# A change to a kernel

A Trainium2 kernel in raw Bass. Each change is traced through the code before it is run; then its result is given, and at the end why.

## The inputs

From the reference program:

~~~python
kernel_name = 'mk_flamingo_gated_d2_seqx_r4_f7d096'
~~~

The reference program's inputs, by name, type and shape:

~~~text
x: float32 [1, 2048, 256]
ctx_2048: float32 [1, 1601, 512]
mask_BxS2_if0: int32 [1, 1601]
mask_BxS2_ik0: int32 [1, 1601]
g_xattn: float32 [2]
g_ffn: float32 [2]
L0_xattn_W_in: float32 [256, 256]
L0_xattn_b_in: float32 [256]
L0_xattn_g_res: float32 [256]
L0_xattn_g_init: float32 [512]
L0_ffn_router_w: float32 [256, 8]
L0_ffn_router_b: float32 [8]
L0_ffn_w1: float32 [8, 256, 2048]
L0_ffn_w2: float32 [8, 1024, 256]
L1_xattn_b: float32 [1]
L1_ffn_rw1: float32 [256, 1024]
L1_ffn_rb1: float32 [1024]
L1_ffn_rw2: float32 [1024, 8]
L1_ffn_rb2: float32 [8]
L1_ffn_w1: float32 [8, 256, 1024]
L1_ffn_b1: float32 [8, 1024]
L1_ffn_w2: float32 [8, 1024, 256]
L1_ffn_b2: float32 [8, 256]
~~~

## The kernel

This version passes the check below. Parts that the changes do not touch are left out, as marked.

~~~python
from contextlib import ExitStack
import numpy as np
import concourse.bass as bass
from concourse import mybir
F32 = mybir.dt.float32
F32R = mybir.dt.float32r
I32 = mybir.dt.int32
U32 = mybir.dt.uint32
BF16 = mybir.dt.bfloat16
ALU = mybir.AluOpType
ACT = mybir.ActivationFunctionType
AX = mybir.AxisListType
P = 128
D = 256
T = 2048
NC = T // P
S2 = 1601
NK = 13
REM = S2 - 12 * P
E = 8
FF = 1024
NT0 = T // P + E - 1
NT1 = 2 * T // P + E - 1
EPS = 1e-5
MASKED = -1e30
BEYOND = -3e38
C_ID, C_L, C_L2, C_U, C_ONE = 0, 128, 256, 384, 512
C_SEG, C_IO8, C_IOT, C_TP, C_SEG16 = 640, 896, 904, 944, 960
C_PAD, C_LAST, C_UI, C_I128 = 1088, 1089, 1090, 1218
C_SEL = 1346
C_N = 1354
SMN = 3080
def constants():
    c = np.zeros((P, C_N), np.float32)
    dt = -np.log(-np.expm1(-0.001))
    a = np.exp(-dt)
    j = np.arange(P)
    gap = (j[None, :] - j[:, None]).astype(np.float64)
    c[:, C_ID:C_ID + P] = np.eye(P)
    c[:, C_L:C_L + P] = np.where(gap >= 0, np.power(a, np.maximum(gap, 0)), 0.0)
    c[:, C_L2:C_L2 + P] = np.power(a, np.minimum(gap + P, 60.0))
    c[:, C_U:C_U + P] = gap > 0
    c[:, C_ONE:C_ONE + P] = 1.0
    seg = np.ones((E, 32), np.float32)
    seg[:, 0] = 0.0
    c[:, C_SEG:C_SEG + E * 32] = seg.reshape(-1)
    c[:, C_SEG16:C_SEG16 + E * 16] = seg[:, :16].reshape(-1)
    c[:, C_IO8:C_IO8 + E] = np.arange(E)
    c[:, C_IOT:C_IOT + 40] = np.arange(40)
    c[:, C_TP:C_TP + NC] = np.arange(NC)[None, :] * P + j[:, None] + 1
    c[REM:, C_PAD] = BEYOND
    c[P - 1, C_LAST] = 1.0
    c[:, C_UI:C_UI + P] = gap >= 0
    c[:, C_I128:C_I128 + P] = j[None, :]
    c[:, C_SEL:C_SEL + E] = j[:, None] % 32 == np.arange(E)[None, :]
    return c
class Chain:
    def __init__(self, sem):
        self.sem, self.n = sem, 0
    def step(self, e, made):
        self.n += 1
        made.then_inc(self.sem, 1)
        e.wait_ge(self.sem, self.n)
def build(nc, cst, x, ctx_2048, plen, kmask, g_xattn, g_ffn, W_in, b_in, g_res, g_init, rw0, rb0, w01, w02,
          att_b, rw1, rb1, rw2, rb2, w11, w12, b12, out):
    es = ExitStack()
    with es:
        def sb(name, shape, dt=F32):
            return es.enter_context(nc.sbuf_tensor(name, shape, dt))[:, :]
        def sem(name):
            return es.enter_context(nc.semaphore(name))
        X = sb("X", [P, NC * D]).rearrange("p (c d) -> p c d", d=D)
        WS = [sb(f"WS{i}", [P, 6144]) for i in range(2)]
        KS = sb("KS", [P, E * NK * P], F32R).rearrange("p (h k) -> p h k", h=E)
        V = sb("V", [P, NK * D]).rearrange("p (c d) -> p c d", d=D)
        Z0 = sb("Z0", [P, 4096])
        Z1 = sb("Z1", [P, 4096])
        QS = [sb(f"QS{i}", [P, 2048], F32R).rearrange("p (h q) -> p h q", h=4) for i in range(2)]
        AK = [sb(f"AK{i}", [P, 1024], F32R).rearrange("p (h c) -> p h c", h=8) for i in range(2)]
        AU = [sb(f"AU{i}", [P, 512], F32R).rearrange("p (h c) -> p h c", h=4) for i in range(2)]
        MBH = sb("MBH", [P, 2 * NK], F32R)
        CT = sb("CT", [P, C_N])
        SM = sb("SM", [P, SMN])
        SI = sb("SI", [P, 168], I32)
        CK = Z1[:, 0:NK * D].rearrange("p (c d) -> p c d", d=D)
        PQ = es.enter_context(nc.psum_tensor("PQ", [P, 2048], F32))[:, :]
        PB = [PQ[:, 512 * i:512 * i + 512] for i in range(4)]
        PB += [es.enter_context(nc.psum_tensor(f"PB{i}", [P, 512], F32))[:, :] for i in range(4, 8)]
        def scratch(name, rows):
            return nc.dram_tensor(name, [rows, D], F32, kind="Internal").ap()
        dep_d, xn0, xn1, yd = (scratch(n, r) for n, r in (
            ("dep_d", NK * P), ("xn0", P + T), ("xn1", P + T), ("yd", P + T)))
        at = [0]
        def sm(n):
            at[0] += n
            assert at[0] <= SMN, at[0]
            return SM[:, at[0] - n:at[0]]
        ident, ones = CT[:, C_ID:C_ID + P], CT[:, C_ONE:C_ONE + P]
        gates, tg, attb, gres = sm(4), sm(4), sm(1), sm(2)
        rw0s, rb0s, rb1s, rb2s = sm(16), sm(8), sm(8), sm(8)
        ssk, ssv, rs, mb = sm(NK), sm(NK), sm(NK), sm(NK)
        st6, mv, rst, rst2, nh = sm(NC * 6), sm(NC * 2), sm(NC), sm(NC), sm(16)
        flag = sm(4)
        lg, la, OH = sm(NC * E), sm(NC * E), sm(2 * NC * E)
        inc, rk = sm(2 * NC * E), sm(2 * NC * E)
        m1, m2, pr, tt, pos = sm(NC), sm(NC), sm(2 * NC), sm(NC), sm(2 * NC)
        nti, bi, bas, far = sm(E), sm(E), sm(E), sm(E)
        tile, lane, tabp, row = sm(2 * NC), sm(2 * NC), sm(40), sm(2 * NC)
        mxx, sc7 = sm(40), sm(280)
        VW = V.rearrange("p c d -> p (c d)")
        KSW = KS.rearrange("p h k -> p (h k)")
        prh, prl = KSW[:, 8192:8192 + 2 * NC], sm(2 * NC)
        plugi, posi, eidi, ntii, mski = SI[:, 0:16], SI[:, 16:48], SI[:, 48:88], SI[:, 88:96], SI[:, 96:109]
        tabi = SI[:, 128:168]
        leni, poi, poh = SI[:, 109:122], SI[:, 56:69], SI[:, 69:82]
        lenf, vv, hi, lo = sm(NK), sm(NK), sm(NK), sm(NK)
        hst, cn, wrp = sm(NC), sm(NC), sm(4)
        hoh = sm(NK * NC).rearrange("p (j c) -> p j c", c=NC)
        LOH = Z0[:, 2304:2304 + NK * P].rearrange("p (j q) -> p j q", q=P)
        iota128 = CT[:, C_I128:C_I128 + P]
        Win = Z0[:, 0:512].rearrange("p (k n) -> p k n", k=2)
        gIB, bIB = Z0[:, 512:768], Z0[:, 768:1024]
        U3 = [Z0[:, 1024 + 256 * i:1280 + 256 * i] for i in range(3)]
        DR = [Z0[:, 1792 + 256 * i:2048 + 256 * i] for i in range(2)]
        zero = Z1[:, 3584:3840]
        HIN = [WS[1][:, 256 * i:256 * i + 256] for i in range(4)]
        HT = [WS[1][:, 1024 + 256 * i:1280 + 256 * i] for i in range(4)]
        DG = [WS[1][:, 2048 + 256 * i:2304 + 256 * i] for i in range(NC)]
        XN, XT = HIN, HT
        FXL = [Z0[:, 256 * i:256 * i + 256] for i in range(2)] + [Z1[:, 3328:3584], Z1[:, 3840:4096]]
        FXT = [Z0[:, 512 + 256 * i:768 + 256 * i] for i in range(2)]
        FS = [Z0[:, 1024 + 512 * i:1536 + 512 * i] for i in range(4)]
        FY = [Z0[:, 3072 + 256 * i:3328 + 256 * i] for i in range(2)]
        B2 = X.rearrange("p c d -> p (c d)")[:, 0:E * D]
        RW1 = Z0[:, 0:2048].rearrange("p (k n) -> p k n", k=2)
        QT = [Z0[:, 2048 + 128 * i:2176 + 128 * i] for i in range(2)]
        REC, OT = Z0[:, 2304:2816], Z0[:, 2816:3328]
        MP = [Z0[:, 3328 + 16 * i:3344 + 16 * i] for i in range(2)]
        MX = Z0[:, 3360:3364]
        RT = Z0[:, 3368:3384]
        GR0 = [WS[1][:, 2048 + 256 * i:2304 + 256 * i] for i in range(NC)]
        PT = [Z1[:, 512 * i:512 * i + 512] for i in range(8)]
        PT += [WS[0][:, 2048 + 512 * i:2560 + 512 * i] for i in range(8)]
        ACC = [WS[i][:, 0:2048] for i in range(2)]
        PIECE = 402
        XR = [WS[1][:, 5120 + 256 * i:5376 + 256 * i] for i in range(4)]
        XG = [WS[1][:, o:o + 1024].rearrange("p (k q) -> p k q", k=2) for o in (2048, 3072, 4096, 0)]
        HR = [Z1[:, 512 * i:512 * i + 512] for i in range(8)]
        RW2 = VW[:, 2560:2816].rearrange("p (f e) -> p f e", e=32)
        LT = Z0[:, 2048:2560]
        mean = mv.rearrange("p (c s) -> p c s", s=2)[:, :, 0]
        var = mv.rearrange("p (c s) -> p c s", s=2)[:, :, 1]
        d_plen, d_cst, d_ck, d_v, d_first, d_small = (sem(n) for n in ("d_plen", "d_cst", "d_ck", "d_v", "d_first", "d_small"))
        d_x = [sem(f"d_x{g}") for g in range(4)]
        d_zero = [sem("d_zero0"), sem("d_zero1")]
        d_dep = [sem(f"d_dep{i}") for i in range(2)]
        d_dg = [sem(f"d_dg{i}") for i in range(4)]
        d_xn = [[sem(f"d_xn{l}{i}") for i in range(4)] for l in range(2)]
        d_up = [[sem(f"d_up{l}{i}") for i in range(2)] for l in range(2)]
        d_down = [[sem(f"d_down{l}{i}") for i in range(2)] for l in range(2)]
        d_bias = sem("d_bias")
        d_xl = [[sem(f"d_xl{l}{i}") for i in range(4)] for l in range(2)]
        d_y = [[sem(f"d_y{l}{i}") for i in range(2)] for l in range(2)]
        d_yd = [sem(f"d_yd{g}") for g in range(4)]
        d_rw1, d_rw2, d_res = sem("d_rw1"), sem("d_rw2"), sem("d_res")
        v_pad, p_set, a_tg = sem("v_pad"), sem("p_set"), sem("a_tg")
        v_len, t_plg, v_loh, v_hst, v_cn, v_plug = (sem(n) for n in ("v_len", "t_plg", "v_loh", "v_hst", "v_cn", "v_plug"))
        a_ss, v_pw, p_pw = sem("a_ss"), sem("v_pw"), sem("p_pw")
        v_u, t_dep, v_dep, v_win = sem("v_u"), sem("t_dep"), sem("v_dep"), sem("v_win")
        v_hin, t_hin, a_ht, t_h, v_h0, v_x1 = (sem(n) for n in ("v_hin", "t_hin", "a_ht", "t_h", "v_h0", "v_x1"))
        v_xn, t_xn, a_xt, t_lg = sem("v_xn"), sem("t_xn"), sem("a_xt"), sem("t_lg")
        v_la, a_ex, v_oh, t_rank, v_slot, t_tab, v_tab, v_eid = (
            [sem(f"{n}{l}") for l in range(2)] for n in ("v_la", "a_ex", "v_oh", "t_rank", "v_slot", "t_tab", "v_tab", "v_eid"))
        v_flag, t_flag, v_mbh, v_ka, t_ka = (sem(n) for n in ("v_flag", "t_flag", "v_mbh", "v_ka", "t_ka"))
        t_tr, a_tr, t_up, t_down, v_y = (
            [sem(f"{n}{l}") for l in range(2)] for n in ("t_tr", "a_tr", "t_up", "t_down", "v_y"))
        a_silu, v_h, a_h = sem("a_silu"), sem("v_h"), sem("a_h")
        v_x2, v_qn, p_q, t_q, a_q, t_pc, v_pc, v_m, t_m, a_m = (
            sem(n) for n in ("v_x2", "v_qn", "p_q", "t_q", "a_q", "t_pc", "v_pc", "v_m", "t_m", "a_m"))
        t_s, a_p, p_acc, t_v, a_ot, a_rec, t_rec, v_rt, t_ot, v_ot, v_x3 = (
            sem(n) for n in ("t_s", "a_p", "p_acc", "t_v", "a_ot", "a_rec", "t_rec", "v_rt", "t_ot", "v_ot", "v_x3"))
        t_xr, v_xr, v_xg, t_hr, a_hr, t_lm, v_lt, t_lt = (
            sem(n) for n in ("t_xr", "v_xr", "v_xg", "t_hr", "a_hr", "t_lm", "v_lt", "t_lt"))
        vc = Chain(sem("v_own"))
        pc = Chain(sem("p_own"))
        def slot_table(l):
            n, cc = (NT0, NT1)[l] + 1, NC * (1 + l)
            lanes = KSW[:, 0:cc * P].rearrange("p (q n) -> p q n", n=P)
            hot = WS[1][:, 4096:4096 + cc * n].rearrange("p (q t) -> p q t", t=n)
            vals = KSW[:, 4096:4096 + 3 * cc * n].rearrange("p (q s t) -> p q s t", s=3, t=n)
            return lanes, hot, vals
        bank_of = {}
        def landed(i, slots):
            return 16 * (i // slots + 1)
        def val_done(n, kc, hh):
            before = 80 * n + 4 * kc + 4 * max(0, (kc - 1) // 2)
            return before + hh + (5 if kc and kc % 2 == 0 else 1)
        def acc_done(n, kc, hh):
            return 24 * n + 4 * (max(kc, 1) // 2) + hh + 1
        def on_pool(kc):
            return kc == 0 or kc % 2 == 1
        def interleaved(maxima, scores, values, attended, turned_out, into_x, prepared):
            side = iter(())
            for step in range(8 * NK + 1):
                n, kc = divmod(step, NK)
                if kc == 0:
                    side = maxima(n + 1) if n < 7 else iter(())
                    next(side, None)
                left = (5, 5, 6)[kc % 3] if kc < NK - 1 else 0
                if n < 8:
                    for hh in range(4):
                        scores(n, kc, hh)
                        if kc:
                            next(side, None)
                        if kc in (2, 3) and n:
                            into_x(n - 1, 4 * (kc - 2) + hh)
                    for _ in range(left - (4 if kc else 0)):
                        next(side, None)
                    if n == 7 and kc:
                        prepared(kc - 1)
                if step:
                    m, j = divmod(step - 1, NK)
                    values(m, j)
                    if j == NK - 1:
                        attended(m)
                if kc == 1 and n and n < 8:
                    turned_out(n - 1)
        mixed = [("x", c) for c in range(4)]
        for c in range(NK):
            mixed += [("dep", c)] + ([("x", 4 + c // 2)] if c % 2 else [])
        mixed += [("x", c) for c in range(10, NC)]
        block = es.enter_context(nc.Block())
        @block.tensor
        def _(e):
            def turned(ring, key, ins, done):
                b = ring["banks"][ring["n"] % len(ring["banks"])]
                ring["n"] += 1
                bank_of[key] = b
                if ring["free"].get(b):
                    e.wait_ge(*ring["free"][b])
                ring["free"][b] = done
                for i, v in enumerate(ins):
                    t = e.transpose(PB[b][:, i * P:i * P + P], v, ident)
                return t
            e.wait_ge(v_len, 1)
            e.wait_ge(d_cst, 16)
            e.matmul(PB[0][:, 0:NK], CT[:, C_UI:C_UI + P], lenf, start=True, stop=True)
            e.matmul(PB[1][:, 0:NK], ones, lenf, start=True, stop=True)
            e.matmul(PB[2][:, 0:1], ones[0:1, :], lenf[0:1, 0:1], start=True, stop=True).then_inc(t_plg, 1)
            e.wait_ge(v_loh, 1)
            for j in range(NK):
                t = e.matmul(PB[3][:, 0:NC], LOH[:, j, :], hoh[:, j, :], start=j == 0, stop=j == NK - 1)
            t.then_inc(t_plg, 1)
            e.wait_ge(v_hst, 1)
            e.matmul(PB[0][:, 0:NC], CT[:, C_UI:C_UI + P], hst, start=True, stop=True)
            e.matmul(PB[1][:, 0:NC], ones, hst, start=True, stop=True).then_inc(t_plg, 1)
            def turn_h(c):
                e.wait_ge(v_hin, c + 1)
                if c >= 2:
                    e.wait_ge(a_ht, c - 1)
                e.transpose(PB[4 + c % 2][:, 0:P], HIN[c % 4][:, 0:P], ident)
                e.transpose(PB[4 + c % 2][:, P:2 * P], HIN[c % 4][:, P:2 * P], ident).then_inc(t_hin, 1)
            def project(b):
                e.wait_ge(a_ht, b + 1)
                if b == 0:
                    e.wait_ge(v_win, 2)
                if b >= 2:
                    e.wait_ge(v_h0, b - 1)
                e.matmul(PB[6 + b % 2][:, 0:D], HT[b % 4][:, 0:P], Win[:, 0, :], start=True, stop=False)
                e.matmul(PB[6 + b % 2][:, 0:D], HT[b % 4][:, P:2 * P], Win[:, 1, :], start=False,
                         stop=True).then_inc(t_h, 1)
            def depool(c):
                bank = PB[2 + c % 2][:, 0:D]
                e.wait_ge(v_u, c + 1)
                if c == 0:
                    e.wait_ge(v_cn, 1)
                if c >= 2:
                    e.wait_ge(v_dep, c - 1)
                t = e.matmul(bank, CT[:, C_L:C_L + P], U3[c % 3], start=True, stop=c == 0)
                if c:
                    t = e.matmul(bank, CT[:, C_L2:C_L2 + P], U3[(c - 1) % 3], start=False, stop=True)
                t.then_inc(t_dep, 1)
            for kind, c in mixed:
                if kind == "dep":
                    depool(c)
                else:
                    turn_h(c)
                    if c:
                        project(c - 1)
                    if c == NC - 1:
                        project(c)
            for c in range(NC + 1):
                if c < NC:
                    e.wait_ge(v_xn, c + 1)
                    if c >= 2:
                        e.wait_ge(a_xt, c - 1)
                    e.transpose(PB[4 + c % 2][:, 0:P], XN[c % 4][:, 0:P], ident)
                    e.transpose(PB[4 + c % 2][:, P:2 * P], XN[c % 4][:, P:2 * P], ident).then_inc(t_xn, 1)
                b = c - 1
                if 0 <= b < NC:
                    e.wait_ge(a_xt, b + 1)
                    if b == 0:
                        e.wait_ge(v_h0, NC)
                        e.wait_ge(d_small, 96)
                    e.matmul(PB[6][:, b * E:b * E + E], XT[b % 4][:, 0:P], rw0s[:, 0:E], start=True, stop=False)
                    e.matmul(PB[6][:, b * E:b * E + E], XT[b % 4][:, P:2 * P], rw0s[:, E:2 * E], start=False,
                             stop=True).then_inc(t_lg, 1)
            def ranks(l):
                n = E * NC * (1 + l)
                e.wait_ge(v_oh[l], 1 + l)
                e.matmul(PB[4][:, 0:n], CT[:, C_U:C_U + P], OH[:, 0:n], start=True, stop=True)
                e.matmul(PB[5][:, 0:n], ones, OH[:, 0:n], start=True, stop=True).then_inc(t_rank[l], 1)
            def tables(l):
                nt, cc = (NT0, NT1)[l], NC * (1 + l)
                lanes, _, vals = slot_table(l)
                for q in range(cc):
                    if q % 8 == 0:
                        e.wait_ge(v_slot[l], q // 8 + 1)
                    t = e.matmul(PB[6][:, 0:3 * nt + 3], lanes[:, q, :], vals[:, q, :, :].rearrange("p s t -> p (s t)"),
                                 start=q == 0, stop=q == cc - 1)
                t.then_inc(t_tab[l], 1)
            ranks(0)
            tables(0)
            e.wait_ge(v_flag, 1)
            e.matmul(PB[4][0:1, 0:P], flag[:, 0:1], ident, start=True, stop=True).then_inc(t_flag, 1)
            e.wait_ge(v_flag, 2)
            e.matmul(PB[4][:, 0:1], CT[0:1, C_ONE:C_ONE + P], flag[0:1, 1:2], start=True, stop=True).then_inc(t_flag, 1)
            def experts(l, nt, ring, extra):
                up_n = 2 * FF if l == 0 else FF
                def turn_x(i):
                    e.wait_ge(d_xl[l][i % 4], landed(i, 4))
                    turned(ring, ("x", l, i), [FXL[i % 4][:, k * P:k * P + P] for k in range(2)],
                           (a_tr[l], ring["n"] + 1)).then_inc(t_tr[l], 1)
                    bank_of["xt", l, i] = ring["n"]
                def up(c):
                    i, n = divmod(c, 2)
                    w = WS[i % 2][:, 0:2 * up_n].rearrange("p (k n) -> p k n", k=2)
                    if n == 0:
                        e.wait_ge(a_tr[l], bank_of["xt", l, i])
                        e.wait_ge(d_up[l][i % 2], landed(i, 2))
                    if l == 0 and c >= 2:
                        e.wait_ge(v_h, c - 1)
                    if l == 1 and c >= 4:
                        e.wait_ge(a_h, c - 3)
                    for part in range(2 - l):
                        bank = PB[2 * (c % 2) + part] if l == 0 else PB[c % 4]
                        for j in range(4):
                            o = part * FF + (4 * n + j) * P
                            for k in range(2):
                                t = e.matmul(bank[:, j * P:j * P + P], w[:, k, o:o + P], FXT[i % 2][:, k * P:k * P + P],
                                             start=k == 0, stop=k == 1)
                        t.then_inc(t_up[l], 1)
                def down(c):
                    i, n = divmod(c, 2)
                    w = WS[i % 2][:, 4096:6144].rearrange("p (c n) -> p c n", c=8)
                    y = PB[6 + i % 2][:, 0:D]
                    e.wait_ge((v_h, a_h)[l], c + 1)
                    if n == 0:
                        e.wait_ge(d_down[l][i % 2], landed(i, 2))
                        if i == 0:
                            e.wait_ge(v_tab[l], 2)
                        if i >= 2:
                            e.wait_ge(v_y[l], i - 1)
                    for j in range(4):
                        t = e.matmul(y, FS[c % 4][:, j * P:j * P + P], w[:, 4 * n + j, :],
                                     start=n == 0 and j == 0, stop=n == 1 and j == 3)
                    t.then_inc(t_down[l], 1)
                turn_x(0)
                for c in range(2 * nt + 1):
                    if c < 2 * nt:
                        up(c)
                    if c % 2 == 0 and c // 2 + 1 < nt:
                        turn_x(c // 2 + 1)
                    if c >= 1:
                        down(c - 1)
                    extra(c)
            ring0 = {"banks": (4, 5), "n": 0, "free": {4: (v_flag, 3), 5: (v_flag, 3)}}
            def keys(c):
                if c % 2 == 0 and 1 <= c // 2 <= NK:
                    k = c // 2 - 1
                    e.wait_ge(v_ka, k + 1)
                    for f in range(2):
                        t = turned(ring0, ("k", k, f), [AK[k % 2][:, 4 * f + h, :].bitcast(F32) for h in range(4)],
                                   (a_tr[0], ring0["n"] + 1))
                        t.then_inc(t_tr[0], 1)
                        bank_of["kt", k, f] = ring0["n"]
            experts(0, NT0, ring0, keys)
            ring = {"banks": (4, 5, 3), "n": 0, "free": dict(ring0["free"])}
            def maxima(n):
                hf = n % 2
                q = QS[n % 2]
                def turn_q(t4):
                    j = 4 * n + t4
                    e.wait_ge(p_q, j + 1)
                    turned(ring, ("q", j), [AK[j % 2][:, h, :].bitcast(F32) for h in range(4)],
                           (a_q, j + 1)).then_inc(t_q, 1)
                def turn_m(t4):
                    j = 4 * n + t4
                    e.wait_ge(v_m, j + 1)
                    turned(ring, ("m", j), [AU[j % 2][:, h, :].bitcast(F32) for h in range(4)],
                           (a_m, j + 1)).then_inc(t_m, 1)
                turn_q(0)
                yield
                for t4 in range(4):
                    e.wait_ge(a_q, 4 * n + t4 + 1)
                    for i in range(16):
                        h, s = divmod(i, 4)
                        r = 16 * (4 * n + t4) + i
                        b = ring["banks"][ring["n"] % 3]
                        ring["n"] += 1
                        bank_of["pc", r] = b
                        if ring["free"].get(b):
                            e.wait_ge(*ring["free"][b])
                        ring["free"][b] = (v_pc, r + 1)
                        e.matmul(PB[b][:, 0:PIECE], q[:, h, t4 * P:t4 * P + P],
                                 KS[:, 4 * hf + h, s * PIECE:(s + 1) * PIECE], start=True,
                                 stop=True).then_inc(t_pc, 1)
                        if i == 6 and t4 < 3:
                            turn_q(t4 + 1)
                        if i == 8 and t4:
                            turn_m(t4 - 1)
                        yield
                turn_m(3)
            def scores(n, kc, hh):
                g = 52 * n + 4 * kc + hh
                if kc == 0 and hh == 0:
                    e.wait_ge(a_m, 4 * n + 4)
                if g >= 3:
                    e.wait_ge(a_p, g - 2)
                e.matmul(PB[g % 3], KS[:, 4 * (n % 2) + hh, kc * P:kc * P + P], QS[n % 2][:, hh, :],
                         start=True, stop=True).then_inc(t_s, 1)
            def summed(n, kc, start, stop, src):
                for hh in range(4):
                    e.matmul(PB[7][32 * hh:32 * hh + 32, :], ones[:, 0:32], src(hh), start=start, stop=stop,
                             tile_position=(0, 32 * hh)).then_inc(t_v, 1)
            def values(n, kc):
                hf = n % 2
                g = 52 * n + 4 * kc
                e.wait_ge(a_p, g + 4)
                if kc == 0 and n:
                    e.wait_ge(a_ot, n)
                for hh in range(4):
                    e.matmul(PB[6][32 * hh:32 * hh + 32, :], V[:, kc, (4 * hf + hh) * 32:(4 * hf + hh) * 32 + 32],
                             PT[(g + hh) % 16], start=kc == 0, stop=kc == NK - 1,
                             tile_position=(0, 32 * hh)).then_inc(t_v, 1)
                if not on_pool(kc):
                    if kc == 2 and n:
                        e.wait_ge(v_rt, n)
                    summed(n, kc, kc == 2, False, lambda hh: PT[(g + hh) % 16])
                if kc == NK - 1:
                    e.wait_ge(p_acc, acc_done(n, NK - 2, 3))
                    summed(n, kc, False, True, lambda hh: ACC[n % 2][:, 512 * hh:512 * hh + 512])
            def turned_out(n):
                e.wait_ge(a_rec, n + 1)
                for j in range(4):
                    t = e.transpose(PB[7][:, j * P:j * P + P], REC[:, j * P:j * P + P], ident)
                t.then_inc(t_rec, 1)
                e.wait_ge(a_ot, n + 1)
                turned(ring, ("o", n), [OT[:, j * P:j * P + P] for j in range(4)], (v_ot, n + 1)).then_inc(t_ot, 1)
            for _ in maxima(0):
                pass
            def prepared(c):
                e.wait_ge(v_xr, c + 1)
                turned(ring, ("xr", c), [XR[c % 4][:, k * P:k * P + P] for k in range(2)],
                       (v_xg, c + 1)).then_inc(t_xr, 1)
            interleaved(maxima, scores, values, lambda n: None, turned_out, lambda n, part: None, prepared)
            def hidden(m):
                g, f = divmod(m, 8)
                if f == 0:
                    e.wait_ge(v_xg, 4 * g + 4)
                if m == 0:
                    e.wait_ge(d_rw1, 16)
                    e.wait_ge(a_p, 416)
                if m >= 3:
                    e.wait_ge(a_hr, m - 2)
                for k in range(2):
                    t = e.matmul(PB[m % 3], RW1[:, k, f * P:f * P + P], XG[g][:, k, :], start=k == 0, stop=k == 1)
                t.then_inc(t_hr, 1)
            def partial_logits(h):
                g, half = divmod(h, 2)
                e.wait_ge(a_hr, 4 * h + 4)
                if h == 0:
                    e.wait_ge(d_rw2, 16)
                    e.wait_ge(a_ot, 8)
                if half == 0 and g:
                    e.wait_ge(v_lt, g)
                for j in range(4):
                    t = e.matmul(PB[6][32 * j:32 * j + 32, :], RW2[:, 4 * half + j, :], HR[(4 * h + j) % 8],
                                 start=half == 0, stop=half == 1, tile_position=(0, 32 * j))
                t.then_inc(t_lm, 1)
            def logits_of(g):
                e.wait_ge(v_lt, g + 1)
                if g == 0:
                    e.wait_ge(v_rt, 8)
                for t4 in range(4):
                    c = 4 * g + t4
                    t = e.matmul(PB[7][:, c * E:c * E + E], LT[:, t4 * P:t4 * P + P], CT[:, C_SEL:C_SEL + E], start=True,
                                 stop=True)
                t.then_inc(t_lt, 1)
# ... lines 500 to 515 left out
        def _(e):
            def stats(c):
                vc.step(e, e.bn_stats(st6[:, 6 * c:6 * c + 6], X[:, c, :]))
                e.bn_aggr(mv[:, 2 * c:2 * c + 2], st6[:, 6 * c:6 * c + 6]).then_inc(vc.sem, 1)
                vc.n += 1
            def inv_std(a=0, b=NC):
                e.wait_ge(vc.sem, vc.n)
                e.tensor_scalar(rst[:, a:b], var[:, a:b], EPS, None, ALU.add).then_inc(v_pw, 1)
# ... lines 524 to 570 left out
            def scaled(c):
                if c >= 4:
                    e.wait_ge(t_hin, c - 3)
                e.tensor_scalar(HIN[c % 4], X[:, c, :], mean[:, c:c + 1], rst2[:, c:c + 1], ALU.subtract,
                                ALU.mult).then_inc(v_hin, 1)
            def projected(b):
                e.wait_ge(t_h, b + 1)
                e.scalar_tensor_tensor(X[:, b, :], PB[6 + b % 2][:, 0:D], tg[:, 0:1], X[:, b, :], ALU.mult,
                                       ALU.add).then_inc(v_h0, 1)
            def evac_dep(c):
                e.wait_ge(t_dep, c + 1)
                if c >= 2:
                    e.wait_ge(d_dep[c % 2], landed(c - 2, 2))
                e.tensor_tensor(DR[c % 2], PB[2 + c % 2][:, 0:D], bIB, ALU.add).then_inc(v_dep, 1)
            for kind, c in mixed:
                if kind == "x":
# ... lines 587 to 591 left out
                    if c >= 2:
                        projected(c - 2)
                else:
                    if c == 0:
                        e.wait_ge(a_ss, 2 * NK)
# ... lines 597 to 610 left out
            def route(l, rb, nt, logits):
# ... lines 612 to 617 left out
                def pick(k, m, done=None):
                    vc.step(e, e.tensor_reduce(m, l3, AX.X, ALU.max))
                    vc.step(e, e.tensor_tensor(a3, l3, m.unsqueeze(2).broadcast_to([P, NC, E]), ALU.is_lt))
                    vc.step(e, e.scalar_tensor_tensor(a3, a3, 100.0, iota, ALU.mult, ALU.add))
                    vc.step(e, e.tensor_reduce(tt, a3, AX.X, ALU.min))
                    e.tensor_tensor(oh[:, k * NC:(k + 1) * NC, :], iota,
                                    tt.unsqueeze(2).broadcast_to([P, NC, E]), ALU.is_equal).then_inc(v_oh[l], 1)
                    e.wait_ge(v_oh[l], k + 1)
                vc.step(e, e.tensor_tensor(l3, logits, rb.unsqueeze(1).broadcast_to([P, NC, E]), ALU.add))
                pick(0, m1)
                if picks == 1:
# ... lines 629 to 631 left out
                    vc.step(e, e.reciprocal(pr[:, 0:NC], pr[:, 0:NC]))
                else:
                    vc.step(e, e.scalar_tensor_tensor(l3, oh[:, 0:NC, :], -3.0e38, l3, ALU.mult, ALU.add))
                    pick(1, m2)
# ... lines 636 to 643 left out
                e.wait_ge(t_rank[l], 1)
                seg = CT[:, C_SEG:C_SEG + n] if picks == 2 else CT[:, C_SEG16:C_SEG16 + n]
                vc.step(e, e.tensor_tensor_scan(inc[:, 0:n], seg, PB[5][:, 0:n], 0.0, ALU.mult, ALU.add))
                vc.step(e, e.tensor_tensor(rk[:, 0:n], inc[:, 0:n], PB[5][:, 0:n], ALU.subtract))
# ... lines 648 to 730 left out
            def experts(l, nt, extra):
                def gated(c):
                    h = FS[c % 4]
                    e.wait_ge(t_up[l], 2 * c + 2)
                    e.wait_ge(a_silu, c + 1)
                    e.tensor_tensor(h, h, PB[2 * (c % 2) + 1], ALU.mult).then_inc(v_h, 1)
                def out_row(i):
                    y = PB[6 + i % 2][:, 0:D]
                    if l == 1:
# ... lines 740 to 743 left out
                        if i < E:
                            bias = B2[:, i * D:i * D + D]
                        else:
                            expert = e.value_load(eidi[0:1, i:i + 1], min_val=0, max_val=E - 1)
                            bias = B2[:, bass.ds(expert * D, D)]
# ... lines 749 to 751 left out
                    if l == 0:
                        e.tensor_scalar(FY[i % 2], y, tabp[:, i:i + 1], None, ALU.mult).then_inc(v_y[l], 1)
                    else:
                        vc.step(e, e.tensor_tensor(FY[i % 2], y, bias, ALU.add))
                        e.tensor_scalar(FY[i % 2], FY[i % 2], tabp[:, i:i + 1], None, ALU.mult).then_inc(v_y[l], 1)
# ... lines 757 to 780 left out
            def added(c):
                e.wait_ge(d_yd[c // 4], 16)
                e.tensor_tensor(X[:, c, :], X[:, c, :], GR0[c], ALU.add).then_inc(v_x2, 1)
                e.wait_ge(v_x2, c + 1)
                stats(c)
            def query_norms(a, b):
                e.tensor_scalar(rst2[:, a:b], rst[:, a:b], flag[:, 2:3], None, ALU.mult).then_inc(v_qn, 1)
            def split(j):
                au = AU[j % 2]
                mp = MP[j % 2].rearrange("p (h s) -> p h s", s=4)
                e.wait_ge(v_pc, 16 * j + 16)
                if j >= 2:
                    e.wait_ge(t_m, j - 1)
                e.tensor_reduce(MX, mp, AX.X, ALU.max)
                vc.step(e, e.tensor_reduce(au[:, :, 97:98], mp, AX.X, ALU.max))
                e.tensor_tensor(au[:, :, 99:100], MX.unsqueeze(2), au[:, :, 97:98].bitcast(F32),
                                ALU.subtract).then_inc(v_m, 1)
            def maxima(n):
                yield
                for t4 in range(4):
                    j = 4 * n + t4
                    for i in range(16):
                        r = 16 * j + i
                        e.wait_ge(t_pc, r + 1)
                        if i == 0 and j >= 2:
                            e.wait_ge(v_m, j - 1)
                        e.tensor_reduce(MP[j % 2][:, i:i + 1], PB[bank_of["pc", r]][:, 0:PIECE], AX.X,
                                        ALU.max).then_inc(v_pc, 1)
                        if i == 15:
                            split(j)
                        if n == 1:
                            rest_of_x(16 * t4 + i)
                        yield
            def rest_of_x(piece):
                if piece % 3 == 0 and piece < 36:
                    added(4 + piece // 3)
                if piece == 36:
                    inv_std(4, NC)
                if piece == 43:
                    e.wait_ge(p_pw, 8)
                    query_norms(4, NC)
            def into_x(n, part):
                qg, hf = divmod(n, 2)
                v = X[:, 4 * qg:4 * qg + 4, hf * P:hf * P + P]
                if part == 0:
                    e.wait_ge(t_rec, n + 1)
                    e.reciprocal(RT, PB[7].rearrange("p (g d) -> p g d", d=32)[:, :, 0]).then_inc(v_rt, 1)
                elif part == 1:
                    e.wait_ge(t_ot, n + 1)
                    e.wait_ge(v_rt, n + 1)
                    e.tensor_tensor(OT.rearrange("p (g d) -> p g d", d=32),
                                    PB[bank_of["o", n]].rearrange("p (g d) -> p g d", d=32),
                                    RT.unsqueeze(2).broadcast_to([P, 16, 32]), ALU.mult).then_inc(v_ot, 1)
                elif part == 2:
                    e.wait_ge(v_ot, n + 1)
                    e.scalar_tensor_tensor(v, OT.rearrange("p (c d) -> p c d", c=4), tg[:, 1:2], v, ALU.mult,
                                           ALU.add).then_inc(v_x3, 1)
                elif part >= 4 and hf:
                    e.wait_ge(v_x3, n + 1)
                    stats(4 * qg + part - 4)
# ... lines 841 to 844 left out
            query_norms(0, 4)
            for _ in maxima(0):
                pass
            def normed(c):
                if c == 0:
                    e.wait_ge(p_pw, 9)
                if c == 12:
                    e.wait_ge(p_pw, 10)
                if c >= 4:
                    e.wait_ge(t_xr, c - 3)
                    e.wait_ge(d_xn[1][c % 4], landed(c - 4, 4))
                e.tensor_scalar(XR[c % 4], X[:, c, :], mean[:, c:c + 1], rst[:, c:c + 1], ALU.subtract,
                                ALU.mult).then_inc(v_xr, 1)
            def grouped(c):
                e.wait_ge(t_xr, c + 1)
                e.tensor_copy(XG[c // 4][:, :, c % 4 * P:c % 4 * P + P],
                              PB[bank_of["xr", c]][:, 0:D].rearrange("p (k q) -> p k q", k=2)).then_inc(v_xg, 1)
            def prepared(c):
                if c == 0:
                    inv_std(0, 12)
                    normed(0)
                if c < 11:
                    normed(c + 1)
                grouped(c)
            interleaved(maxima, lambda *a: None, lambda *a: None, lambda n: None, lambda n: None, into_x, prepared)
            for part in range(8):
                into_x(7, part)
            inv_std(12, NC)
            e.wait_ge(t_v, 640)
            def partial(g):
                e.wait_ge(t_lm, 2 * g + 2)
                if g:
                    e.wait_ge(t_lt, g)
                e.tensor_copy(LT, PB[6]).then_inc(v_lt, 1)
# ... lines 879 to 889 left out
        def _(e):
# ... lines 891 to 921 left out
            def experts(l, nt, extra):
                def turn_x(i):
                    e.wait_ge(t_tr[l], bank_of["xt", l, i])
                    if i >= 2:
                        e.wait_ge(t_up[l], (2 - l) * 2 * (i - 1))
                    e.activation(FXT[i % 2], PB[bank_of["x", l, i]][:, 0:D], ACT.Copy).then_inc(a_tr[l], 1)
                def gated(c):
                    i, n = divmod(c, 2)
                    e.wait_ge(t_up[l], 2 * c + 1 if l == 0 else c + 1)
                    if c >= 4:
                        e.wait_ge(t_down[l], c - 3)
                    if l == 0:
                        e.activation(FS[c % 4], PB[2 * (c % 2)], ACT.Silu).then_inc(a_silu, 1)
                    else:
                        for j in range(4):
                            o = 2 * FF + 4 * n + j
# ... lines 938 to 947 left out
            def keys(c):
                if c % 2 == 0 and 1 <= c // 2 <= NK:
                    k = c // 2 - 1
                    for f in range(2):
                        e.wait_ge(t_tr[0], bank_of["kt", k, f])
                        e.activation(KS[:, 4 * f:4 * f + 4, k * P:k * P + P],
                                     PB[bank_of["k", k, f]].rearrange("p (h k) -> p h k", h=4),
                                     ACT.Copy).then_inc(a_tr[0], 1)
            experts(0, NT0, keys)
            def maxima(n):
                q = QS[n % 2]
                def turn_q(t4):
                    j = 4 * n + t4
                    e.wait_ge(t_q, j + 1)
                    if n >= 2 and t4 == 0:
                        e.wait_ge(t_s, 52 * (n - 1))
                    e.activation(q[:, :, t4 * P:t4 * P + P], PB[bank_of["q", j]].rearrange("p (h k) -> p h k", h=4),
                                 ACT.Copy).then_inc(a_q, 1)
                def turn_m(t4):
                    j = 4 * n + t4
                    e.wait_ge(t_m, j + 1)
                    e.activation(q[96:128, :, t4 * P:t4 * P + P],
                                 PB[bank_of["m", j]][96:128, :].rearrange("p (h k) -> p h k", h=4),
                                 ACT.Copy).then_inc(a_m, 1)
                turn_q(0)
                yield
                for t4 in range(4):
                    for i in range(16):
                        if i == 6 and t4 < 3:
                            turn_q(t4 + 1)
                        if i == 8 and t4:
                            turn_m(t4 - 1)
                        yield
                turn_m(3)
            def scores(n, kc, hh):
                g = 52 * n + 4 * kc + hh
                e.wait_ge(t_s, g + 1)
                if g >= 16:
                    m, rest = divmod(g - 16, 52)
                    k, h = divmod(rest, 4)
                    e.wait_ge(t_v, val_done(m, k, h))
                    if on_pool(k):
                        e.wait_ge(p_acc, acc_done(m, k, h))
                e.activation(PT[g % 16], PB[g % 3], ACT.Exp).then_inc(a_p, 1)
            def attended(n):
                e.wait_ge(t_v, 80 * n + 80)
                if n:
                    e.wait_ge(v_x3, n)
                e.activation(OT, PB[6], ACT.Copy).then_inc(a_ot, 1)
                e.activation(REC, PB[7], ACT.Copy).then_inc(a_rec, 1)
            for _ in maxima(0):
                pass
            interleaved(maxima, scores, lambda *a: None, attended, lambda n: None, lambda n, part: None, lambda c: None)
            for m in range(32):
                f = m % 8
# ... lines 1003 to 1010 left out
        def _(e):
# ... lines 1012 to 1024 left out
            def power(v, n):
                e.wait_ge(v_pw, n)
                e.tensor_tensor(v, v, nh[:, 0:v.shape[1]], ALU.pow).then_inc(p_pw, 1)
# ... lines 1028 to 1042 left out
                def fetch(i):
                    if i >= 4:
                        e.wait_ge(t_tr[l], bank_of["xt", l, i - 4])
                    e.indirect_dma_start(FXL[i % 4], None, xn, bass.IndirectOffsetOnAxis(
                        ap=tabi[:, i:i + 1].bitcast(U32), axis=0)).then_inc(d_xl[l][i % 4], 16)
                def give(i):
                    e.wait_ge(v_y[l], i + 1)
                    if i:
                        e.wait_ge(d_y[l][(i - 1) % 2], landed(i - 1, 2))
                    e.indirect_dma_start(into, bass.IndirectOffsetOnAxis(ap=tabi[:, i:i + 1].bitcast(U32), axis=0),
                                         FY[i % 2], None, **add).then_inc(d_y[l][i % 2], 16)
# ... lines 1054 to 1065 left out
            def queries(j):
# ... lines 1067 to 1070 left out
                q3 = qt.rearrange("p (h d) -> p h d", h=4)
                e.wait_ge(v_qn, 2 if qg else 1)
                if j < 2:
                    e.wait_ge(t_tr[0], bank_of["kt", NK - 1, 1])
                    for o, v in ((96, 1.0), (97, 0.0), (98, 1.0), (99, 0.0)):
                        e.memset(a[:, 0:4, o:o + 1].bitcast(F32), v)
                else:
                    e.wait_ge(t_q, j - 1)
                pc.step(e, e.tensor_scalar(qt, X[:, c, hf * P:hf * P + P], mean[:, c:c + 1], rst2[:, c:c + 1],
# ... lines 1080 to 1084 left out
            for j in range(6):
                queries(j)
            def maxima(n):
                yield
                for t4 in range(4):
                    for i in range(16):
                        if n == 1 and t4 == 2 and i == 5:
                            power(rst[:, 4:NC], 8)
                        if i == (12 if n == 1 and t4 == 2 else 6) and 4 * n + t4 + 2 < 32:
                            queries(4 * n + t4 + 2)
                        yield
            def scores(n, kc, hh):
                if n == 7 and kc == 1 and hh == 0:
                    power(rst[:, 0:12], 9)
                if not on_pool(kc) or kc == 0:
                    return
                g = 52 * n + 4 * kc + hh
                acc = ACC[n % 2][:, 512 * hh:512 * hh + 512]
                e.wait_ge(a_p, g + 1)
                if kc == 1:
                    if n >= 2:
                        e.wait_ge(t_v, 80 * (n - 1))
                    e.tensor_tensor(acc, PT[(g - 4) % 16], PT[g % 16], ALU.add).then_inc(p_acc, 1)
                else:
                    e.wait_ge(p_acc, acc_done(n, kc - 2, hh))
                    e.tensor_tensor(acc, acc, PT[g % 16], ALU.add).then_inc(p_acc, 1)
            interleaved(maxima, scores, lambda *a: None, lambda n: None, lambda n: None, lambda n, part: None, lambda c: None)
            power(rst[:, 12:NC], 10)
            e.wait_ge(d_res, 64)
# ... lines 1114 to 1117 left out
        def _(e):
# ... lines 1119 to 1140 left out
            def experts(l, nt, w_up, w_down, free):
                up_n = 4 * FF if l == 0 else 2 * FF + 8
                regs = {}
                def row(i, n):
                    return bass.ds(regs[i] * n, n) if i >= E else slice(i * n, i * n + n)
                def load_up(i):
                    if i >= 2:
                        e.wait_ge(t_up[l], (2 - l) * 2 * (i - 1))
                        if l == 1:
                            e.wait_ge(a_h, 2 * (i - 1))
                    if i >= E:
                        if i == E:
                            e.wait_ge(v_eid[l], 1)
                        regs[i] = e.value_load(eidi[0:1, i:i + 1], min_val=0, max_val=E - 1)
                    e.dma_start(WS[i % 2][:, 0:up_n], w_up[row(i, P), :]).then_inc(d_up[l][i % 2], 16)
                def load_down(i):
                    if i >= 2:
                        e.wait_ge(t_down[l], 2 * (i - 2) + 2)
                    e.dma_start(WS[i % 2][:, 4096:6144], w_down[row(i, P), :]).then_inc(d_down[l][i % 2], 16)
# ... lines 1160 to 1173 left out
            def free0(i):
                if i == 1:
                    e.wait_ge(t_tab[0], 1)
                    e.wait_ge(d_xl[0][0], 16)
                    for k in range(4):
                        e.wait_ge(d_xn[0][k], landed(NC - 1, 4))
# ... lines 1180 to 1187 left out
            def finished(g):
                e.wait_ge(v_x3, 2 * g + 2)
                e.dma_start(out[P + 512 * g:P + 512 * g + 512, :].rearrange("(c p) d -> p c d", p=P),
                            X[:, 4 * g:4 * g + 4, :]).then_inc(d_res, 16)
            def stored(a, b):
                for c in range(a, b):
                    e.wait_ge(v_xr, c + 1)
                    e.dma_start(xn1[(c + 1) * P:(c + 2) * P, :], XR[c % 4]).then_inc(d_xn[1][c % 4], 16)
# ... lines 1196 to 1200 left out
            def free1(i):
                if i == 1:
                    stored(12, NC)
                    finished(3)
                    e.wait_ge(d_res, 64)
                    e.dma_start(B2, b12.partition_broadcast(P)).then_inc(d_bias, 16)
                    e.wait_ge(t_tab[1], 1)
                    e.wait_ge(d_xl[1][0], 16)
# ... lines 1209 to 1212 left out
def kernel(x, ctx_2048, mask_BxS2_if0, mask_BxS2_ik0, g_xattn, g_ffn, L0_xattn_W_in, L0_xattn_b_in, L0_xattn_g_res,
# ... lines 1214 to 1217 left out
    def arr(a, *shape):
        return np.ascontiguousarray(np.asarray(a).reshape(shape))
    def by_partition(a, n):
        a = np.asarray(a).reshape(-1)
        r = np.zeros(n * P, a.dtype)
        r[:a.size] = a
        return np.ascontiguousarray(r.reshape(n, P).T)
    def blocks(w, k):
        w = np.asarray(w)
        return np.ascontiguousarray(w.reshape(E, k, P, -1).transpose(0, 2, 1, 3).reshape(E * P, -1))
# ... lines 1228 to 1255 left out
    for name, a in ins.items():
        arrays["in_" + name] = a
        args[name] = nc.dram_tensor("in_" + name, a.shape, mybir.dt.from_np(a.dtype), kind="ExternalInput").ap()
    out = nc.dram_tensor("out_0", (P + T, D), F32, kind="ExternalOutput").ap()
# ... lines 1260 to 1263 left out
~~~

## The check

Each version is built for the chip and then run in the instruction-level simulator with its race detector on. The run must end, and the outputs must be finite and agree with the reference within bounds. A version can fail by a data race, a semaphore race, a deadlock, NaN or inf, wrong values, a read of memory that it has not written, or a refusal by the build. The simulator fills memory that was never written with NaN and refuses most reads of bytes that still belong to an earlier tile.

## Change 1, to the kernel above

~~~diff
--- before.py
+++ after.py
@@ -200,21 +200,22 @@
         def on_pool(kc):
             return kc == 0 or kc % 2 == 1
         def interleaved(maxima, scores, values, attended, turned_out, into_x, prepared):
-            side = iter(())
+            parts = {(2, 0): 0, (2, 2): 1, (3, 1): 2, (4, 0): 4, (4, 1): 5, (4, 2): 6, (4, 3): 7}
+            side = maxima(1)
+            next(side)
             for step in range(8 * NK + 1):
                 n, kc = divmod(step, NK)
-                if kc == 0:
-                    side = maxima(n + 1) if n < 7 else iter(())
-                    next(side, None)
                 left = (5, 5, 6)[kc % 3] if kc < NK - 1 else 0
                 if n < 8:
                     for hh in range(4):
                         scores(n, kc, hh)
-                        if kc:
-                            next(side, None)
-                        if kc in (2, 3) and n:
-                            into_x(n - 1, 4 * (kc - 2) + hh)
-                    for _ in range(left - (4 if kc else 0)):
+                        next(side, None)
+                        if n and (kc, hh) in parts:
+                            into_x(n - 1, parts[kc, hh])
+                    for _ in range(left - 4):
+                        next(side, None)
+                    if kc == NK - 1:
+                        side = maxima(n + 2) if n < 6 else iter(())
                         next(side, None)
                     if n == 7 and kc:
                         prepared(kc - 1)
~~~

### Trace

1. The diff is one hunk in `interleaved`, which sets the issue order on TensorE, VectorE, ScalarE and GpSimd.
 - `side = maxima(1)` and its first `next` move ahead of the loop. Later generators start at `kc == NK - 1` as `maxima(n + 2)`. Touched: `turn_q(0)`, `ring`, `p_q`, `t_q`, `a_q`, `t_s`, `QS`, `AK`.
 - `next(side, None)` now follows every `scores` call, at `kc == 0` too; the tail runs `left - 4` times. Touched: `t_pc`, `v_pc`, banks 4, 5, 3.
 - `into_x` part 0 stays at (2,0). Part 1 moves from (2,1) to (2,2), part 2 from (2,2) to (3,1), parts 4 to 7 from `kc` 3 to `kc` 4, and part 3 is dropped. Touched: `v_rt`, `v_ot`, `v_x3`, `OT`, `X`, `bank_of["o", n]`.

2. Does each step still consume the same pieces? A generator yields once at the start and then 64 times; the 66th `next` runs `turn_m(3)`. At `kc` 0 the old code made 5 tail calls, and the new code makes 4 + 1. For `kc` 1 to 11 the count is 4 + (`left` − 4) in both. The running totals are 5, 10, 16, 21, 26, 32, and 64 after `kc` 11. At `kc` 12, `range(-4)` is empty and the call at `hh` 0 runs `turn_m(3)` before `side` is replaced. The last generator is `maxima(7)`, started at n = 5 and consumed during n = 6, as before. Part 3 matches no branch of `into_x`, so nothing is lost with it.

3. Is the earlier `turn_q(0)` safe? On TensorE it now precedes `values(n, 11)` instead of following it.
 - For n = 0 it is j = 8 and waits on `e.wait_ge(p_q, j + 1)`, that is 9. GpSimd calls `queries(8)` in `maxima(1)` at `t4` 2, `i` 12, the 45th piece, during `kc` 8. The start of `queries` is left out; its printed wait `e.wait_ge(t_q, j - 1)` needs only `t_q` ≥ 7.
 - Ring count: each `maxima` takes 64 + 4 + 4 = 72 uses, so `maxima(0)` and `maxima(1)` take indices 0 to 143. `turn_q(0)` of `maxima(2)` is index 144, bank 4. The previous user is index 141, piece r = 126, freed by `(v_pc, 127)`, which VectorE posts after `t_pc` ≥ 127 without needing `values`.
 - On ScalarE the copy into `QS[0]` waits on `e.wait_ge(t_s, 52 * (n - 1))`, 52 for `maxima(2)`. All 52 score matmuls of n = 0 are issued before it. Its neighbours are unchanged, the `Exp` of (0,12,3) and then that of (1,0,0), since `values` is empty on this engine.
 The `t_s` wait orders the overwrite, and no cycle forms.

4. Pieces between the `kc` 0 scores. TensorE at (1,0,0) waits for `a_m` ≥ 8, which ScalarE posted in `turn_m(3)` at (0,12,0). Piece 0 then waits on `e.wait_ge(a_q, 4 * n + t4 + 1)`, 9, from the copy of step 3. Scores use `PB[g % 3]`, banks 0 to 2, and pieces use banks 4, 5, 3, so the two never share a bank. The `a_p` waits need earlier scores. On VectorE `scores` is empty, and on GpSimd it adds nothing at `kc` 0, so their order is the same.

5. Which TensorE instruction needs part 1? The ring on TensorE during n = 1, with `side = maxima(2)` and `t4` 0, r = 128 + i, banks `(4, 5, 3)`:
 - `kc` 0: i = 0 to 4, indices 145 to 149.
 - `kc` 1: i = 5, 6 at 150, 151; `turn_q(1)` at 152; i = 7, 8, 9 at 153 to 155. `turn_m` is skipped because `t4` is 0.
 - End of `kc` 1: `turned_out(0)` runs `turned(ring, ("o", n), ..., (v_ot, n + 1))` at index 156. 156 % 3 = 0 gives bank 4, and `ring["free"][4] = (v_ot, 1)`.
 - (2,0): i = 10, index 157, bank 5. (2,1): i = 11, index 158, bank 3.
 - (2,2): i = 12, r = 140, index 159, bank 4. `e.wait_ge(*ring["free"][b])` is `v_ot` ≥ 1, and it stands before the matmul that takes `t_pc` from 140 to 141.

6. VectorE over the same slots. In the loop body `next(side, None)` comes before `into_x`.
 - (2,0): the reduce for r = 138 waits for `t_pc` ≥ 139, then part 0 waits for `t_rec` ≥ 1 and posts `v_rt`.
 - (2,1): the reduce for r = 139 waits for `t_pc` ≥ 140. No part follows.
 - (2,2): `e.wait_ge(t_pc, r + 1)` with r = 140 needs 141. Only after it comes part 1, whose `tensor_tensor` carries `.then_inc(v_ot, 1)`.
 With part 1 at (2,1), as in the old order, the increment came ahead of the wait for 141. Now it is behind that wait.

7. Can anything else break the cycle? In the printed code `v_ot` is incremented only in part 1, and n = 1 is the first trip that calls `into_x`, so its value is 0. `t_pc` is incremented only by the piece matmuls, and the one for r = 140 and all later ones are issued after the `v_ot` wait. The Trainium skill, page "PSUM — Partial Sum Buffer", states that the VectorE queue is strict FIFO and that matmuls start and complete in program order. VectorE therefore cannot run part 1 past its wait, and TensorE cannot supply a 141st increment. TensorE waits for `v_ot` ≥ 1 and VectorE waits for `t_pc` ≥ 141, on every schedule.

8. Middle and last trips. For n = 2 to 6 the pattern repeats: the "o" entry is followed by i = 10, 11, 12, and the third use returns to its bank in a ring of three. For n = 7 `side` is empty, so no piece wait would precede part 1, but that trip is not reached.

9. The other moved parts, briefly.
 - Part 0 still posts `v_rt` at (2,0), ahead of `e.wait_ge(v_rt, n)` in `values` for `kc` 2.
 - Part 2 at (3,1) keeps `e.wait_ge(v_ot, n + 1)`. ScalarE's next write of `OT` in `attended` waits on `e.wait_ge(v_x3, n)` about ten steps later.
 - Parts 4 to 7 keep `e.wait_ge(v_x3, n + 1)`. The stats of chunks 8 to 11 are issued at n = 6, `kc` 4, before `inv_std(0, 12)` at n = 7, `kc` 1.
 None of these adds an unordered access. No operand, shape or allocation changes, and the `bank_of` keys are the same.

10. Weighing. The moves of steps 3, 4 and 9 are closed by waits that remain in place, and no fault appears during n = 0 or before (1,2,2). The cycle of steps 5 to 7 follows from printed lines alone and does not depend on timing. The run is expected to stall at n = 1, `kc` 2, `hh` 2, with TensorE held on `v_ot` for bank 4 and VectorE held on `t_pc` ≥ 141.

Verdict before the run: it deadlocks (chance of passing: 2 in 100).

### Result

The version deadlocked.

~~~text
DeadlockException: Deadlock detected!
simulate(): machine quiescent with 34 timeline(s) still parked — deadlock:
  core 0 I-10308: parked on SemWait { wait: SyncWait { sync_type: semaphore, id: 224, ant_name: Some("t_s"), wait_mode: sem_ge_imm, wait_value: Some(64), wait_reg: None }, receive_overhead_ns: 4 }
  core 0 I-12828: parked on SemWait { wait: SyncWait { sync_type: semaphore, id: 225, ant_name: Some("a_p"), wait_mode: sem_ge_imm, wait_value: Some(65), wait_reg: None }, receive_overhead_ns: 8 }
  core 0 I-14316: parked on SemWait { wait: SyncWait { sync_type: semaphore, id: 234, ant_name: Some("v_x3"), wait_mode: sem_ge_imm, wait_value: Some(2), wait_reg: None }, receive_overhead_ns: 0 }
  core 0 I-2355: parked on SemWait { wait: SyncWait { sync_type: semaphore, id: 233, ant_name: Some("v_ot"), wait_mode: sem_ge_imm, wait_value: Some(1), wait_reg: None }, receive_overhead_ns: 29 }
[cut]
~~~

## Trying a fix

Steps 5 to 7 found it. I-2355 waits for v_ot at 1, the bank 4 wait at (1,2,2). I-12828, on a_p at 65, and the t_s wait at 64 are downstream. The printed message is cut. Part 1 must precede VectorE's wait for t_pc 141, so it returns to (2,1).

~~~diff
--- before.py
+++ after.py
@@ -201,5 +201,5 @@
             return kc == 0 or kc % 2 == 1
         def interleaved(maxima, scores, values, attended, turned_out, into_x, prepared):
-            parts = {(2, 0): 0, (2, 2): 1, (3, 1): 2, (4, 0): 4, (4, 1): 5, (4, 2): 6, (4, 3): 7}
+            parts = {(2, 0): 0, (2, 1): 1, (3, 1): 2, (4, 0): 4, (4, 1): 5, (4, 2): 6, (4, 3): 7}
             side = maxima(1)
             next(side)
~~~

At (2,1) part 1 follows the reduce of r = 139 and needs t_ot from turned_out, issued a step earlier; v_ot then rises before either engine reaches r = 140. The same order holds for n = 2 to 6, and n = 7 has no pieces. The remaining risk is a race that the stall hid, from the earlier turn_q(0) or the later parts 2 and 4 to 7; their printed waits appear to cover them. Chance of passing: 92 in 100.

The patched version passed the check.

The run confirms that nothing hidden behind the stall fails the check; the patched version was not run on a chip. The patch cures the fault. It gives up only the later slot for part 1; the other moves stay. No other printed place needs mending. The forecast's "before either engine reaches r = 140" holds for VectorE; TensorE may reach that wait first and park until part 1 runs.

## Why change 1 failed

The rule comes from the code: a ring bank is reused only after `e.wait_ge(*ring["free"][b])` passes, so the increment that frees it must be issued ahead of its own engine's wait on the matmul that reuses it, or on anything that depends on that matmul. Before the change, part 1 at (2,1) ensured this: the last piece wait ahead of it was the one for 140, which piece r = 139 supplies without needing `v_ot`.

A chip would hang too (not run): the Trainium skill, "Debugging Trainium Hangs", lists unsatisfiable semaphore waits as a cause of hangs.

The trace in hindsight. The trace's verdict was right. Steps 5 to 7 decided it, and they hold. Step 3 rested partly on `queries`, whose start is left out, and step 7 could vouch for `v_ot` increments only in the printed lines; the parked wait on `v_ot` settles the latter. VectorE's wait for `t_pc` 141 is not among the printed lines of the message; it follows from the order in the code, and the parked `t_s` wait at 64 agrees, since TensorE stopped before the score of (1,2,3). The patched version keeps the moves that steps 3, 4 and 9 discuss and passes, so those moves are sound in the simulator; on a chip they are not run. The trace named no second fault, and none showed.

To carry over. When a consumer that frees a PSUM ring bank is moved later in a shared issue schedule, count the ring uses until that bank comes round, and check that the freeing increment is issued ahead of its engine's wait on the matmul that reuses the bank, or on anything that depends on that matmul.
